# Square and first-order term formation regrouped into fewer, wider matmuls, with PSUM evacuation shared between ScalarE and VectorE; chunked W1 load and later setup and MLP steps

A Trainium2 kernel in raw Bass, reviewed for correctness before it was run.

## The reference

~~~python
import numpy as np
import jax
import jax.numpy as jnp
def _softmax(x, axis=-1):
    return jax.nn.softmax(x, axis=axis)
def _gelu(x):
    return jax.nn.gelu(x, approximate=True)
def _silu(x):
    return jax.nn.silu(x)
def _sigmoid(x):
    return jax.nn.sigmoid(x)
def _layernorm(x, axis=-1, eps=1e-05):
    m = jnp.mean(x, axis=axis, keepdims=True)
    v = jnp.var(x, axis=axis, keepdims=True)
    return (x - m) / jnp.sqrt(v + eps)
def _scatter_add(tgt, idx, src, axis=0):
    return tgt.at[idx].add(src)
def _segment_sum(src, seg, n):
    return jax.ops.segment_sum(src, seg, n)
kernel_name = 'mk_dlrm_tower_d1_rec_r8_53da0d'
def setup_inputs(seed: int=0):
    np.random.seed(seed)
    _w = jnp.asarray
    def _rec_inputs():
        import jax
        import jax.numpy as jnp
        _tk = jax.random.key(seed)
        dense_ctx = jax.random.normal(jax.random.fold_in(_tk, 190), (512, 16), jnp.float32)
        ids = jnp.stack([jax.random.randint(jax.random.fold_in(_tk, 200 + f), (512,), 0, v, jnp.int32) for f, v in enumerate([1250, 1250, 125000, 1250, 12500, 1250, 1000, 12500, 12500, 1250, 1000, 125000, 12500, 1250, 1250, 125000, 125000, 1000, 1250, 1250, 1000, 1000, 1000, 1000, 12500, 1000, 1250, 1000, 1250, 1250, 1250, 1000])], axis=1)
        tbl_0 = 0.05 * jax.random.normal(jax.random.fold_in(_tk, 500 + 0), (1250, 32), jnp.float32)
        tbl_1 = 0.05 * jax.random.normal(jax.random.fold_in(_tk, 500 + 1), (1250, 32), jnp.float32)
        tbl_2 = 0.05 * jax.random.normal(jax.random.fold_in(_tk, 500 + 2), (125000, 32), jnp.float32)
        tbl_3 = 0.05 * jax.random.normal(jax.random.fold_in(_tk, 500 + 3), (1250, 32), jnp.float32)
        tbl_4 = 0.05 * jax.random.normal(jax.random.fold_in(_tk, 500 + 4), (12500, 32), jnp.float32)
        tbl_5 = 0.05 * jax.random.normal(jax.random.fold_in(_tk, 500 + 5), (1250, 32), jnp.float32)
        tbl_6 = 0.05 * jax.random.normal(jax.random.fold_in(_tk, 500 + 6), (1000, 32), jnp.float32)
        tbl_7 = 0.05 * jax.random.normal(jax.random.fold_in(_tk, 500 + 7), (12500, 32), jnp.float32)
        tbl_8 = 0.05 * jax.random.normal(jax.random.fold_in(_tk, 500 + 8), (12500, 32), jnp.float32)
        tbl_9 = 0.05 * jax.random.normal(jax.random.fold_in(_tk, 500 + 9), (1250, 32), jnp.float32)
        tbl_10 = 0.05 * jax.random.normal(jax.random.fold_in(_tk, 500 + 10), (1000, 32), jnp.float32)
        tbl_11 = 0.05 * jax.random.normal(jax.random.fold_in(_tk, 500 + 11), (125000, 32), jnp.float32)
        tbl_12 = 0.05 * jax.random.normal(jax.random.fold_in(_tk, 500 + 12), (12500, 32), jnp.float32)
        tbl_13 = 0.05 * jax.random.normal(jax.random.fold_in(_tk, 500 + 13), (1250, 32), jnp.float32)
        tbl_14 = 0.05 * jax.random.normal(jax.random.fold_in(_tk, 500 + 14), (1250, 32), jnp.float32)
        tbl_15 = 0.05 * jax.random.normal(jax.random.fold_in(_tk, 500 + 15), (125000, 32), jnp.float32)
        tbl_16 = 0.05 * jax.random.normal(jax.random.fold_in(_tk, 500 + 16), (125000, 32), jnp.float32)
        tbl_17 = 0.05 * jax.random.normal(jax.random.fold_in(_tk, 500 + 17), (1000, 32), jnp.float32)
        tbl_18 = 0.05 * jax.random.normal(jax.random.fold_in(_tk, 500 + 18), (1250, 32), jnp.float32)
        tbl_19 = 0.05 * jax.random.normal(jax.random.fold_in(_tk, 500 + 19), (1250, 32), jnp.float32)
        tbl_20 = 0.05 * jax.random.normal(jax.random.fold_in(_tk, 500 + 20), (1000, 32), jnp.float32)
        tbl_21 = 0.05 * jax.random.normal(jax.random.fold_in(_tk, 500 + 21), (1000, 32), jnp.float32)
        tbl_22 = 0.05 * jax.random.normal(jax.random.fold_in(_tk, 500 + 22), (1000, 32), jnp.float32)
        tbl_23 = 0.05 * jax.random.normal(jax.random.fold_in(_tk, 500 + 23), (1000, 32), jnp.float32)
        tbl_24 = 0.05 * jax.random.normal(jax.random.fold_in(_tk, 500 + 24), (12500, 32), jnp.float32)
        tbl_25 = 0.05 * jax.random.normal(jax.random.fold_in(_tk, 500 + 25), (1000, 32), jnp.float32)
        tbl_26 = 0.05 * jax.random.normal(jax.random.fold_in(_tk, 500 + 26), (1250, 32), jnp.float32)
        tbl_27 = 0.05 * jax.random.normal(jax.random.fold_in(_tk, 500 + 27), (1000, 32), jnp.float32)
        tbl_28 = 0.05 * jax.random.normal(jax.random.fold_in(_tk, 500 + 28), (1250, 32), jnp.float32)
        tbl_29 = 0.05 * jax.random.normal(jax.random.fold_in(_tk, 500 + 29), (1250, 32), jnp.float32)
        tbl_30 = 0.05 * jax.random.normal(jax.random.fold_in(_tk, 500 + 30), (1250, 32), jnp.float32)
        tbl_31 = 0.05 * jax.random.normal(jax.random.fold_in(_tk, 500 + 31), (1000, 32), jnp.float32)
        _rk = jax.random.fold_in(_tk, 7)
        W_top1 = 0.0606339 * jax.random.normal(jax.random.fold_in(_tk, 801), (272, 512), jnp.float32)
        W_top2 = 0.0441942 * jax.random.normal(jax.random.fold_in(_tk, 802), (512, 256), jnp.float32)
        W_top3 = 0.0625 * jax.random.normal(jax.random.fold_in(_tk, 803), (256, 1), jnp.float32)
        b_top1 = jnp.zeros((512,), jnp.float32)
        b_top2 = jnp.zeros((256,), jnp.float32)
        return (dense_ctx, ids, tbl_0, tbl_1, tbl_2, tbl_3, tbl_4, tbl_5, tbl_6, tbl_7, tbl_8, tbl_9, tbl_10, tbl_11, tbl_12, tbl_13, tbl_14, tbl_15, tbl_16, tbl_17, tbl_18, tbl_19, tbl_20, tbl_21, tbl_22, tbl_23, tbl_24, tbl_25, tbl_26, tbl_27, tbl_28, tbl_29, tbl_30, tbl_31, W_top1, b_top1, W_top2, b_top2, W_top3)
    dense_ctx, ids, tbl_0, tbl_1, tbl_2, tbl_3, tbl_4, tbl_5, tbl_6, tbl_7, tbl_8, tbl_9, tbl_10, tbl_11, tbl_12, tbl_13, tbl_14, tbl_15, tbl_16, tbl_17, tbl_18, tbl_19, tbl_20, tbl_21, tbl_22, tbl_23, tbl_24, tbl_25, tbl_26, tbl_27, tbl_28, tbl_29, tbl_30, tbl_31, W_top1, b_top1, W_top2, b_top2, W_top3 = _rec_inputs()
    def _L0_rec_setup():
        import jax, jax.numpy as jnp
        import numpy as np
        B, N, K = (256, 32, 32)
        CIN_SIZE = [128, 128]
        key = jax.random.key(seed)
        k1, k2, k3 = jax.random.split(key, 3)
        inputs = jax.random.normal(k1, (B, N, K), dtype=jnp.float32)
        W0 = jax.random.normal(k2, (N * N, CIN_SIZE[0]), dtype=jnp.float32) * 0.04
        W1 = jax.random.normal(k3, (N * CIN_SIZE[0], CIN_SIZE[1]), dtype=jnp.float32) * 0.02
        return {'inputs': inputs, 'W0': W0, 'W1': W1}
    _L0_rec_all = _L0_rec_setup()
    _L0_rec_in = {k: v for k, v in _L0_rec_all.items() if k in ('W0', 'W1')}
    del _L0_rec_all
    return {'dense_ctx': dense_ctx, 'ids': ids, 'tbl_0': tbl_0, 'tbl_1': tbl_1, 'tbl_2': tbl_2, 'tbl_3': tbl_3, 'tbl_4': tbl_4, 'tbl_5': tbl_5, 'tbl_6': tbl_6, 'tbl_7': tbl_7, 'tbl_8': tbl_8, 'tbl_9': tbl_9, 'tbl_10': tbl_10, 'tbl_11': tbl_11, 'tbl_12': tbl_12, 'tbl_13': tbl_13, 'tbl_14': tbl_14, 'tbl_15': tbl_15, 'tbl_16': tbl_16, 'tbl_17': tbl_17, 'tbl_18': tbl_18, 'tbl_19': tbl_19, 'tbl_20': tbl_20, 'tbl_21': tbl_21, 'tbl_22': tbl_22, 'tbl_23': tbl_23, 'tbl_24': tbl_24, 'tbl_25': tbl_25, 'tbl_26': tbl_26, 'tbl_27': tbl_27, 'tbl_28': tbl_28, 'tbl_29': tbl_29, 'tbl_30': tbl_30, 'tbl_31': tbl_31, 'W_top1': W_top1, 'b_top1': b_top1, 'W_top2': W_top2, 'b_top2': b_top2, 'W_top3': W_top3, 'L0_rec_W0': _L0_rec_in['W0'], 'L0_rec_W1': _L0_rec_in['W1']}
def reference(dense_ctx, ids, tbl_0, tbl_1, tbl_2, tbl_3, tbl_4, tbl_5, tbl_6, tbl_7, tbl_8, tbl_9, tbl_10, tbl_11, tbl_12, tbl_13, tbl_14, tbl_15, tbl_16, tbl_17, tbl_18, tbl_19, tbl_20, tbl_21, tbl_22, tbl_23, tbl_24, tbl_25, tbl_26, tbl_27, tbl_28, tbl_29, tbl_30, tbl_31, W_top1, b_top1, W_top2, b_top2, W_top3, L0_rec_W0, L0_rec_W1):
    import jax
    import jax.numpy as jnp
    def _L0_rec_ref(inputs, W0, W1):
        import jax, jax.numpy as jnp
        import numpy as np
        B, N, K = (256, 32, 32)
        CIN_SIZE = [128, 128]
        b, n, k = inputs.shape
        x = inputs
        res = []
        for W in (W0, W1):
            prev = x.shape[1]
            z = jnp.einsum('bhd,bmd->bhmd', inputs, x).reshape(b, n * prev, k)
            x = jnp.einsum('bpd,pj->bjd', z, W)
            res.append(x)
        out = jnp.sum(jnp.concatenate(res, axis=1), axis=-1)
        return out
    e = jnp.stack([tbl_0[ids[:, 0]], tbl_1[ids[:, 1]], tbl_2[ids[:, 2]], tbl_3[ids[:, 3]], tbl_4[ids[:, 4]], tbl_5[ids[:, 5]], tbl_6[ids[:, 6]], tbl_7[ids[:, 7]], tbl_8[ids[:, 8]], tbl_9[ids[:, 9]], tbl_10[ids[:, 10]], tbl_11[ids[:, 11]], tbl_12[ids[:, 12]], tbl_13[ids[:, 13]], tbl_14[ids[:, 14]], tbl_15[ids[:, 15]], tbl_16[ids[:, 16]], tbl_17[ids[:, 17]], tbl_18[ids[:, 18]], tbl_19[ids[:, 19]], tbl_20[ids[:, 20]], tbl_21[ids[:, 21]], tbl_22[ids[:, 22]], tbl_23[ids[:, 23]], tbl_24[ids[:, 24]], tbl_25[ids[:, 25]], tbl_26[ids[:, 26]], tbl_27[ids[:, 27]], tbl_28[ids[:, 28]], tbl_29[ids[:, 29]], tbl_30[ids[:, 30]], tbl_31[ids[:, 31]]], axis=1)
    z = _L0_rec_ref(e, L0_rec_W0, L0_rec_W1)
    z = z.reshape(z.shape[0], -1)
    h = jnp.concatenate([z, dense_ctx], axis=1)
    h = jnp.maximum(h @ W_top1 + b_top1, 0.0)
    h = jnp.maximum(h @ W_top2 + b_top2, 0.0)
    y = h @ W_top3
    return y
_drawn_inputs = setup_inputs
def setup_inputs(seed=0):
    import zlib
    import numpy as np
    out = dict(_drawn_inputs(seed))
    spreads = {'b_top1': (0.0, 0.1), 'b_top2': (0.0, 0.1)}
    factors = {'tbl_0': 5.001,
     'tbl_1': 4.933,
     'tbl_2': 4.979,
     'tbl_3': 5.139,
     'tbl_4': 5.186,
     'tbl_5': 4.967,
     'tbl_6': 5.068,
     'tbl_7': 5.0,
     'tbl_8': 5.08,
     'tbl_9': 5.007,
     'tbl_10': 4.504,
     'tbl_11': 5.243,
     'tbl_12': 5.213,
     'tbl_13': 4.728,
     'tbl_14': 4.902,
     'tbl_15': 5.003,
     'tbl_16': 5.232,
     'tbl_17': 4.996,
     'tbl_18': 5.367,
     'tbl_19': 5.516,
     'tbl_20': 4.609,
     'tbl_21': 4.688,
     'tbl_22': 5.22,
     'tbl_23': 4.831,
     'tbl_24': 5.094,
     'tbl_25': 5.125,
     'tbl_26': 4.712,
     'tbl_27': 4.919,
     'tbl_28': 5.306,
     'tbl_29': 5.272,
     'tbl_30': 4.82,
     'tbl_31': 4.544,
     'L0_rec_W1': 8.0}
    for name, (base, spread) in spreads.items():
        noise = np.random.default_rng([zlib.crc32(name.encode()), seed]).standard_normal(out[name].shape)
        drawn = base * np.exp(spread * noise) if base else spread * noise
        out[name] = jnp.asarray(drawn.astype(out[name].dtype))
    for name, factor in factors.items():
        out[name] = (out[name] * factor).astype(out[name].dtype)
    return out
~~~

## The kernel before

This version passed the check below.

~~~python
import concourse.bass as bass
from concourse import mybir
from contextlib import ExitStack
P = 128
F = 32
D = 32
C = 128
HALF = F // 2
ROT = HALF // 2
PAIRS = HALF * (HALF - 1) // 2
EXT = HALF + ROT
Q = P // D
BB = P // Q
UB = 8
UNITS = BB // UB
GB = 4
HJ = F // 4
BANK = 512
EMB_RING = 2
def build(nc, ids, tables, W0, W1, W_top1, b_top1, W_top2, b_top2, W_top3, dense, identity, out, scratch):
    fp32, i32 = mybir.dt.float32, mybir.dt.int32
    ALU, ACT = mybir.AluOpType, mybir.ActivationFunctionType
    B = ids.shape[0]
    TILES = B // P
    NX = dense.shape[1]
    H1, H2 = W_top1.shape[1], W_top2.shape[1]
    M1, M2 = H1 // P, H2 // P
    ctx = ExitStack()
    with ctx:
        def sb(name, shape, dt=fp32):
            return ctx.enter_context(nc.sbuf_tensor(name, shape, dt))
        def sem(name):
            return ctx.enter_context(nc.semaphore(name))
        def view(handle, offset, dims, part=None):
            whole = handle[tuple(slice(None) for _ in handle.shape)] if part is None else \
                handle[(slice(*part),) + tuple(slice(None) for _ in handle.shape[1:])]
            return bass.AP(whole.tensor, whole.offset + offset, [list(whole.ap[0])] + dims)
        idx = sb("idx", [P, TILES, F], i32)
        emb = sb("emb", [P, EMB_RING, F * D])
        ET = sb("ET", [P, 2, EXT, BB])
        z = sb("z", [P, 2, UB, 2 * PAIRS])
        z2 = sb("z2", [P, 2, UB, 2 * F])
        E = sb("E", [P, 2, UB, Q * F])
        tri = sb("tri", [P, 2, F, P])
        tsg = sb("tsg", [P, 2, HJ, P])
        V = sb("V", [P, 2, F, C])
        VS = sb("VS", [P, HJ, C])
        W0g = sb("W0g", [P, HJ, C])
        w0 = sb("w0", [P, F * F // P, C])
        w1 = sb("w1", [P, F, C])
        w0T = sb("w0T", [P, F * F])
        w0sym = sb("w0sym", [P, 2, HALF, EXT])
        w0pair = sb("w0pair", [P, 2, PAIRS])
        w0x = sb("w0x", [P, 2, HALF, HALF])
        corr1 = sb("corr1", [P, HALF, C])
        corr2 = sb("corr2", [P, HALF, C])
        corrS = sb("corrS", [P, HJ, C])
        ident = sb("ident", [P, P])
        dense_in = sb("dense_in", [P, TILES, NX])
        denseT = sb("denseT", [NX, B])
        wt1 = sb("wt1", [P, 2, H1])
        wt1d = sb("wt1d", [NX, H1])
        wt2 = sb("wt2", [P, M1, H2])
        wt3 = sb("wt3", [P, M2])
        bt1 = sb("bt1", [P, M1])
        bt2 = sb("bt2", [P, M2])
        x = sb("x", [P, 2, P])
        xd = sb("xd", [NX, P])
        h1 = sb("h1", [P, M1, P])
        h2 = sb("h2", [P, M2, P])
        yrow = sb("yrow", [1, B])
        cross = tri
        def bank(name):
            return ctx.enter_context(nc.psum_tensor(name, [P, BANK], fp32))
        pair_ps = [[bank(f"pair{s}_{c}") for c in range(2)] for s in range(2)]
        sg_ps = [bank(f"sg_{c}") for c in range(2)]
        acc_ps = bank("acc")
        hid_ps = bank("hid")
        setup_ps = [pair_ps[0][0], pair_ps[0][1], pair_ps[1][0], pair_ps[1][1], sg_ps[0], sg_ps[1]]
        ids_loaded = sem("ids_loaded")
        w0_loaded = sem("w0_loaded")
        ident_loaded = sem("ident_loaded")
        w1_loaded = [sem(f"w1_loaded{s}") for s in range(2)]
        small_loaded = sem("small_loaded")
        dense_loaded = sem("dense_loaded")
        gathered = [sem(f"gathered{i}") for i in range(EMB_RING)]
        setup_mm = sem("setup_mm")
        setup_act = sem("setup_act")
        setup_dve = sem("setup_dve")
        w0sym_ready = sem("w0sym_ready")
        w0prep_ready = sem("w0prep_ready")
        corrS_zero = sem("corrS_zero")
        E_zero = sem("E_zero")
        cross_stored = [sem(f"cross_stored{s}") for s in range(2)]
        corr_loaded = [sem(f"corr_loaded{s}") for s in range(2)]
        v_half = sem("v_half")
        vs_ready = sem("vs_ready")
        et_ready = sem("et_ready")
        z_ready = sem("z_ready")
        e_ready = sem("e_ready")
        t_formed = sem("t_formed")
        t_act = sem("t_act")
        t_dve = sem("t_dve")
        acc_ready = sem("acc_ready")
        x_ready = sem("x_ready")
        h1_mm = sem("h1_mm")
        h1_ready = sem("h1_ready")
        h2_mm = sem("h2_mm")
        h2_ready = sem("h2_ready")
        y_mm = sem("y_mm")
        y_ready = sem("y_ready")
        y_stored = sem("y_stored")
        N_W0T = F * F // BANK
        N_DENSE = N_W0T
        N_CROSS = N_DENSE + 1
        WPB = BANK // C
        CROSS_BANKS = 2 * 2 * HALF // WPB
        N_MAIN = N_CROSS + CROSS_BANKS
        N_SQ = N_MAIN + 2 * F // WPB
        N_SETUP = N_SQ + HJ // WPB
        def act_banks(n):
            return n // 2 + 1
        def dve_banks(n):
            return (n + 1) // 2
        def cross_bank(s, r, w):
            return N_CROSS + (s * 2 + r) * (HALF // WPB) + w
        SMALL = 7
        CORR_DMAS = 2 * ROT + 2
        block = ctx.enter_context(nc.Block())
        @block.sync
        def _(sp):
            sp.dma_start(idx[:, :, :], ids.rearrange("(t p) f -> p t f", p=P)).then_inc(ids_loaded, 16)
            sp.dma_start(w0[:, :, :], W0.rearrange("(t p) c -> p t c", p=P)).then_inc(w0_loaded, 16)
            sp.dma_start(ident[:, :], identity).then_inc(ident_loaded, 16)
            for s in range(2):
                sp.dma_start(w1[:, s * HALF:(s + 1) * HALF, :],
                             W1.rearrange("(h m) j -> m h j", m=C)[:, s * HALF:(s + 1) * HALF, :]).then_inc(w1_loaded[s], 16)
            for t in range(TILES):
                sp.dma_start(dense_in[:, t, :],
                             dense[t * P:(t + 1) * P, :].rearrange("(q b) n -> b q n", q=Q)).then_inc(dense_loaded, 16)
            for j in range(4):
                sp.dma_start(W0g[32 * j:32 * j + F, :, :],
                             W0.rearrange("(f j h) c -> j f h c", j=4, h=HJ)[j]).then_inc(small_loaded, 16)
            sp.dma_start(wt1[:, :, :], W_top1[0:2 * C, :].rearrange("(k p) n -> p k n", p=P)).then_inc(small_loaded, 16)
            sp.dma_start(wt1d[:, :], W_top1[2 * C:2 * C + NX, :]).then_inc(small_loaded, 16)
            sp.dma_start(wt2[:, :, :], W_top2.rearrange("(k p) n -> p k n", p=P)).then_inc(small_loaded, 16)
            sp.dma_start(wt3[:, :], W_top3).then_inc(small_loaded, 16)
            sp.dma_start(bt1[:, :], b_top1).then_inc(small_loaded, 16)
            sp.dma_start(bt2[:, :], b_top2).then_inc(small_loaded, 16)
            for s in range(2):
                for r in range(2):
                    sp.wait_ge(setup_act, act_banks(cross_bank(s, r, HALF // WPB - 1)))
                    sp.wait_ge(setup_dve, dve_banks(cross_bank(s, r, HALF // WPB - 1)))
                    rows = scratch[s][r * ROT:(r + 1) * ROT, :, :, :].rearrange("o t w j -> (o t) w j")
                    src = view(cross, (s * 2 + r) * HALF * C, [[C, HALF], [1, C]])
                    sp.dma_start(rows[:, 0:HALF, :], src).then_inc(cross_stored[s], 16)
                    sp.dma_start(rows[:, HALF:EXT, :], view(cross, (s * 2 + r) * HALF * C, [[C, ROT], [1, C]]))\
                      .then_inc(cross_stored[s], 16)
                    if r == 0:
                        again = scratch[s][HALF:EXT, :, :, :].rearrange("o t w j -> (o t) w j")
                        sp.dma_start(again[:, 0:HALF, :], src).then_inc(cross_stored[s], 16)
            so, st, sw = HALF * EXT * C, EXT * C, C
            for s in range(2):
                sp.wait_ge(cross_stored[s], 16 * 5)
                if s == 0:
                    sp.wait_ge(corrS_zero, 1)
                else:
                    sp.wait_ge(v_half, 2)
                whole = scratch[s][:, :, :, :]
                for k in range(1, ROT + 1):
                    n = HALF if k < ROT else ROT
                    part = (k - 1) * HALF
                    for dst, off in ((corr1, k * so), (corr2, k * sw)):
                        sp.dma_start(dst[part:part + n, :, :],
                                     bass.AP(whole.tensor, off, [[so + sw, n], [st, HALF], [1, C]]))\
                          .then_inc(corr_loaded[s], 16)
                for jj in range(2):
                    j = 2 * (1 - s) + jj
                    sp.dma_start(corrS[32 * j + s * HALF:32 * j + s * HALF + HALF, :, :],
                                 bass.AP(whole.tensor, jj * HJ * st, [[so + sw, HALF], [st, HJ], [1, C]]))\
                      .then_inc(corr_loaded[s], 16)
            sp.wait_ge(y_ready, TILES)
            sp.dma_start(out.rearrange("b o -> o b"), yrow[0:1, :]).then_inc(y_stored, 16)
            sp.wait_ge(y_stored, 16)
        @block.gpsimd
        def _(pool):
            pool.wait_ge(ids_loaded, 16)
            for t in range(TILES):
                if t >= EMB_RING:
                    pool.wait_ge(et_ready, t - EMB_RING + 1)
                for f in range(F):
                    pool.indirect_dma_start(
                        out=emb[:, t % EMB_RING, f * D:(f + 1) * D], out_offset=None, in_=tables[f][:, :],
                        in_offset=bass.IndirectOffsetOnAxis(ap=idx[:, t, f:f + 1], axis=0),
                    ).then_inc(gathered[t % EMB_RING], 16)
        @block.scalar
        def _(act):
            def setup_copy(n, dst, rows=P):
                act.wait_ge(setup_mm, n + 1)
                nc.scalar.copy(dst, setup_ps[n % 6][0:rows, :]).then_inc(setup_act, 1)
            def spread(u, ring, count):
                for q in range(Q):
                    lo, hi = q * D, (q + 1) * D
                    nc.scalar.copy(view(E, ring * UB * Q * F + q * F, [[Q * F, UB], [HALF, 2], [1, HALF]], (lo, hi)),
                                   view(ET, u * UB, [[1, UB], [EXT * BB, 2], [BB, HALF]], (lo, hi)))
                nc.scalar.copy(view(z2, ring * UB * 2 * F + F, [[2 * F, UB], [HALF, 2], [1, HALF]]),
                               view(ET, u * UB, [[1, UB], [EXT * BB, 2], [BB, HALF]])).then_inc(e_ready, 1)
            def empty(u, c, group):
                col = (u * UB + c * GB) * Q
                act.wait_ge(t_formed, group)
                nc.scalar.copy(view(tri, col, [[1, GB * Q], [P, F]], (0, PAIRS)),
                               view(pair_ps[0][c], 0, [[F, GB * Q], [1, F]], (0, PAIRS)))
                nc.scalar.copy(view(tsg, col, [[HJ * P, 2], [1, GB * Q], [P, HJ]]),
                               view(sg_ps[c], 0, [[GB * Q * HJ, 2], [HJ, GB * Q], [1, HJ]])).then_inc(t_act, 1)
            def mlp_input(t):
                act.wait_ge(acc_ready, t + 1)
                nc.scalar.copy(xd[:, :], denseT[:, bass.ts(t, P)])
                nc.scalar.copy(x[:, :, :], acc_ps[:, 0:2 * P].rearrange("p (k b) -> p k b", k=2)).then_inc(x_ready, 1)
            def mlp_hidden1(t):
                act.wait_ge(h1_mm, t + 1)
                for m in range(M1):
                    last = nc.scalar.activation(h1[:, m, :], hid_ps[:, m * P:(m + 1) * P], ACT.Relu, bias=bt1[:, m:m + 1])
                last.then_inc(h1_ready, 1)
            def mlp_hidden2(t):
                act.wait_ge(h2_mm, t + 1)
                for m in range(M2):
                    last = nc.scalar.activation(h2[:, m, :], acc_ps[:, (2 + m) * P:(3 + m) * P], ACT.Relu, bias=bt2[:, m:m + 1])
                last.then_inc(h2_ready, 1)
            def mlp_output(t):
                act.wait_ge(y_mm, t + 1)
                nc.scalar.copy(yrow[0:1, bass.ts(t, P)].rearrange("o (q b) -> o b q", q=Q),
                               hid_ps[0:1, 0:P].rearrange("o (b q) -> o b q", q=Q)).then_inc(y_ready, 1)
            def tile(t, first):
                act.wait_ge(et_ready, t + 1)
                for u in range(UNITS):
                    if not (first and u < 2):
                        act.wait_ge(t_formed, 2 * (t * UNITS + u) - 2)
                    spread(u, u % 2, None)
                    if not first:
                        if u == 1:
                            mlp_input(t - 1)
                        if u == 3:
                            mlp_hidden1(t - 1)
                    if u >= 1:
                        for c in range(2):
                            empty(u - 1, c, 2 * (t * UNITS + u - 1) + c + 1)
                if not first:
                    mlp_hidden2(t - 1)
                for c in range(2):
                    empty(UNITS - 1, c, 2 * (t * UNITS + UNITS - 1) + c + 1)
                if not first:
                    mlp_output(t - 1)
            setup_copy(0, w0T[:, 0:BANK])
            setup_copy(N_DENSE, denseT[:, :], NX)
            for n in range(N_CROSS, N_MAIN):
                if n % 2 == 0:
                    setup_copy(n, view(cross, (n - N_CROSS) * BANK, [[1, BANK]]))
            for n in range(N_MAIN, N_SQ):
                if n % 2 == 0:
                    setup_copy(n, view(V, (n - N_MAIN) * BANK, [[1, BANK]], (0, PAIRS)), PAIRS)
            for n in range(N_SQ, N_SETUP):
                if n % 2 == 0:
                    setup_copy(n, view(VS, (n - N_SQ) * BANK, [[1, BANK]]))
            act.wait_ge(E_zero, 1)
            for s in range(2):
                act.wait_ge(cross_stored[s], 16 * 5)
            act.wait_ge(small_loaded, 16 * (SMALL + 3))
            tile(0, True)
            with act.Fori(1, TILES) as t:
                tile(t, False)
            mlp_input(TILES - 1)
            mlp_hidden1(TILES - 1)
            mlp_hidden2(TILES - 1)
            mlp_output(TILES - 1)
        @block.vector
        def _(dve):
            def setup_copy(n, dst, rows=P):
                dve.wait_ge(setup_mm, n + 1)
                nc.vector.tensor_copy(dst, setup_ps[n % 6][0:rows, :]).then_inc(setup_dve, 1)
            def add_corrections(s):
                own = V[0:PAIRS, s, (1 - s) * HALF:(2 - s) * HALF, :]
                dve.wait_ge(corr_loaded[s], 16 * CORR_DMAS)
                for n, corr in enumerate((corr1, corr2)):
                    nc.vector.tensor_tensor(own, own, corr[0:PAIRS, :, :], ALU.add).then_inc(v_half, 1)
                    dve.wait_ge(v_half, 2 * s + n + 1)
            def transpose_tile(t, slot, gathers):
                dve.wait_ge(gathered[slot], gathers)
                for s in range(2):
                    nc.vector.transpose(view(ET, s * EXT * BB, [[1, HALF * BB]]), emb[:, slot, s * HALF * D:(s + 1) * HALF * D])
                    last = nc.vector.transpose(view(ET, (s * EXT + HALF) * BB, [[1, ROT * BB]]),
                                               emb[:, slot, s * HALF * D:(s * HALF + ROT) * D])
                last.then_inc(et_ready, 1)
                dve.wait_ge(et_ready, t + 1)
            def products(u, ring):
                o = u * UB
                for s in range(2):
                    nc.vector.tensor_tensor(
                        view(z, ring * UB * 2 * PAIRS + s * PAIRS, [[2 * PAIRS, UB], [HALF, ROT - 1], [1, HALF]]),
                        view(ET, s * EXT * BB + o, [[1, UB], [0, ROT - 1], [BB, HALF]]),
                        view(ET, s * EXT * BB + BB + o, [[1, UB], [BB, ROT - 1], [BB, HALF]]), ALU.mult)
                nc.vector.tensor_tensor(
                    view(z, ring * UB * 2 * PAIRS + HALF * (ROT - 1), [[2 * PAIRS, UB], [PAIRS, 2], [1, ROT]]),
                    view(ET, o, [[1, UB], [EXT * BB, 2], [BB, ROT]]),
                    view(ET, ROT * BB + o, [[1, UB], [EXT * BB, 2], [BB, ROT]]), ALU.mult)
                e = view(ET, o, [[1, UB], [EXT * BB, 2], [BB, HALF]])
                nc.vector.tensor_tensor(view(z2, ring * UB * 2 * F, [[2 * F, UB], [HALF, 2], [1, HALF]]),
                                        e, e, ALU.mult).then_inc(z_ready, 1)
            def empty(u, c, group):
                col = (u * UB + c * GB) * Q
                dve.wait_ge(t_formed, group)
                nc.vector.tensor_copy(view(tri, F * P + col, [[1, GB * Q], [P, F]], (0, PAIRS)),
                                      view(pair_ps[1][c], 0, [[F, GB * Q], [1, F]], (0, PAIRS))).then_inc(t_dve, 1)
            def tile(t, slot, gathers, first):
                if not first:
                    dve.wait_ge(e_ready, t * UNITS)
                transpose_tile(t, slot, gathers)
                for u in range(UNITS):
                    if not (first and u < 2):
                        dve.wait_ge(t_formed, 2 * (t * UNITS + u) - 2)
                    products(u, u % 2)
                    if u >= 1:
                        for c in range(2):
                            empty(u - 1, c, 2 * (t * UNITS + u - 1) + c + 1)
                for c in range(2):
                    empty(UNITS - 1, c, 2 * (t * UNITS + UNITS - 1) + c + 1)
            nc.vector.memset(E[:, :, :, :], 0.0).then_inc(E_zero, 1)
            nc.vector.memset(corrS[:, :, :], 0.0).then_inc(corrS_zero, 1)
            setup_copy(1, w0T[:, BANK:2 * BANK])
            dve.wait_ge(setup_act, 1)
            dve.wait_ge(setup_dve, 1)
            for s in range(2):
                o = s * HALF * (F + 1)
                nc.vector.tensor_tensor(w0x[:, s, :, :],
                                        view(w0T, s * HALF * F + (1 - s) * HALF, [[F, HALF], [1, HALF]]),
                                        view(w0T, (1 - s) * HALF * F + s * HALF, [[1, HALF], [F, HALF]]), ALU.add)
                for q0, q1 in ((0, HALF), (HALF, EXT)):
                    n = q1 - q0
                    last = nc.vector.tensor_tensor(w0sym[:, s, :, q0:q1], view(w0T, o, [[F, HALF], [1, n]]),
                                                   view(w0T, o, [[1, HALF], [F, n]]), ALU.add)
            last.then_inc(w0sym_ready, 1)
            dve.wait_ge(w0sym_ready, 1)
            for s in range(2):
                nc.vector.tensor_copy(view(w0pair, s * PAIRS, [[HALF, ROT - 1], [1, HALF]]),
                                      view(w0sym, s * HALF * EXT + 1, [[1, ROT - 1], [EXT + 1, HALF]]))
                last = nc.vector.tensor_copy(view(w0pair, s * PAIRS + HALF * (ROT - 1), [[1, ROT]]),
                                             view(w0sym, s * HALF * EXT + ROT, [[EXT + 1, ROT]]))
            last.then_inc(w0prep_ready, 1)
            for n in range(N_CROSS, N_MAIN):
                if n % 2 == 1:
                    setup_copy(n, view(cross, (n - N_CROSS) * BANK, [[1, BANK]]))
            for n in range(N_MAIN, N_SQ):
                if n % 2 == 1:
                    setup_copy(n, view(V, (n - N_MAIN) * BANK, [[1, BANK]], (0, PAIRS)), PAIRS)
            for n in range(N_SQ, N_SETUP):
                if n % 2 == 1:
                    setup_copy(n, view(VS, (n - N_SQ) * BANK, [[1, BANK]]))
            dve.wait_ge(setup_act, act_banks(N_SETUP - 1))
            dve.wait_ge(setup_dve, dve_banks(N_SETUP - 1))
            for s in range(2):
                dve.wait_ge(cross_stored[s], 16 * 5)
            add_corrections(0)
            tile(0, 0, 16 * F, True)
            add_corrections(1)
            nc.vector.tensor_tensor(VS[:, :, :], VS[:, :, :], corrS[:, :, :], ALU.add).then_inc(vs_ready, 1)
            tile(1, 1, 16 * F, False)
            with dve.Fori(1, TILES // EMB_RING) as i:
                for slot in range(EMB_RING):
                    tile(i * EMB_RING + slot, slot, (i + 1) * (16 * F), False)
        @block.tensor
        def _(pe):
            def setup_bank(n):
                if n >= 6:
                    if n % 2 == 0:
                        pe.wait_ge(setup_act, act_banks(n - 6))
                    else:
                        pe.wait_ge(setup_dve, dve_banks(n - 6))
                return setup_ps[n % 6]
            def form(u, t, first):
                ring = u % 2
                pe.wait_ge(z_ready, t * UNITS + u + 1)
                pe.wait_ge(e_ready, t * UNITS + u + 1)
                for c in range(2):
                    if not (first and u == 0):
                        pe.wait_ge(t_act, 2 * (t * UNITS + u) + c - 1)
                        pe.wait_ge(t_dve, 2 * (t * UNITS + u) + c - 1)
                    for b in range(GB):
                        bb = c * GB + b
                        for s in range(2):
                            nc.tensor.matmul(pair_ps[s][c][0:PAIRS, b * Q * F:(b + 1) * Q * F],
                                             z[:, ring, bb, s * PAIRS:(s + 1) * PAIRS], E[:, ring, bb, :],
                                             start=True, stop=True)
                    for b in range(GB):
                        bb = c * GB + b
                        for g in range(2):
                            for j in range(4):
                                o = (g * GB + b) * Q * HJ
                                last = nc.tensor.matmul(
                                    sg_ps[c][32 * j:32 * j + F, o:o + Q * HJ], z2[:, ring, bb, g * F:(g + 1) * F],
                                    view(E, (ring * UB + bb) * Q * F + j * HJ, [[F, Q], [1, HJ]]), start=True, stop=True)
                    last.then_inc(t_formed, 1)
            def contract(t, wait_v, between):
                pe.wait_ge(t_act, 2 * UNITS * (t + 1))
                pe.wait_ge(t_dve, 2 * UNITS * (t + 1))
                if wait_v:
                    pe.wait_ge(v_half, 2)
                for s in range(2):
                    if wait_v and s == 1:
                        pe.wait_ge(v_half, 4)
                    for h in range(F):
                        nc.tensor.matmul(acc_ps[:, P:2 * P], V[0:PAIRS, s, h, :], tri[0:PAIRS, s, h, :],
                                         start=(s == 0 and h == 0), stop=False)
                    if s == 0 and between:
                        between()
                if wait_v:
                    pe.wait_ge(vs_ready, 1)
                for h in range(HJ):
                    nc.tensor.matmul(acc_ps[:, P:2 * P], VS[:, h, :], tsg[:, 0, h, :], start=False, stop=(h == HJ - 1))
                for h in range(HJ):
                    last = nc.tensor.matmul(acc_ps[:, 0:P], W0g[:, h, :], tsg[:, 1, h, :], start=(h == 0), stop=(h == HJ - 1))
                last.then_inc(acc_ready, 1)
            def mlp1(t):
                pe.wait_ge(x_ready, t + 1)
                for m in range(M1):
                    o = hid_ps[:, m * P:(m + 1) * P]
                    for k in range(2):
                        nc.tensor.matmul(o, wt1[:, k, m * P:(m + 1) * P], x[:, k, :], start=(k == 0), stop=False)
                    last = nc.tensor.matmul(o, wt1d[:, m * P:(m + 1) * P], xd[:, :], start=False, stop=True)
                last.then_inc(h1_mm, 1)
            def mlp2(t):
                pe.wait_ge(h1_ready, t + 1)
                for m in range(M2):
                    for k in range(M1):
                        last = nc.tensor.matmul(acc_ps[:, (2 + m) * P:(3 + m) * P], wt2[:, k, m * P:(m + 1) * P],
                                                h1[:, k, :], start=(k == 0), stop=(k == M1 - 1))
                last.then_inc(h2_mm, 1)
            def mlp3(t):
                pe.wait_ge(h2_ready, t + 1)
                for k in range(M2):
                    last = nc.tensor.matmul(hid_ps[0:1, 0:P], wt3[:, k:k + 1], h2[:, k, :], start=(k == 0), stop=(k == M2 - 1))
                last.then_inc(y_mm, 1)
            pe.wait_ge(ident_loaded, 16)
            pe.wait_ge(w0_loaded, 16)
            for n in range(N_W0T):
                for i in range(BANK // P):
                    last = nc.tensor.transpose(setup_ps[n][:, i * P:(i + 1) * P], w0[:, n * (BANK // P) + i, :], ident[:, :])
                last.then_inc(setup_mm, 1)
            pe.wait_ge(dense_loaded, 16 * TILES)
            for t in range(TILES):
                last = nc.tensor.transpose(setup_ps[N_DENSE][0:NX, t * P:(t + 1) * P], dense_in[:, t, :], ident[:, :])
            last.then_inc(setup_mm, 1)
            pe.wait_ge(w0prep_ready, 1)
            for s in range(2):
                pe.wait_ge(w1_loaded[s], 16)
                for r in range(2):
                    for w in range(HALF // WPB):
                        n = cross_bank(s, r, w)
                        nc.tensor.matmul(setup_bank(n)[:, :], w0x[:, s, r * ROT:(r + 1) * ROT, :].rearrange("m o t -> m (o t)"),
                                         w1[:, s * HALF + w * WPB:s * HALF + (w + 1) * WPB, :].rearrange("m w j -> m (w j)"),
                                         start=True, stop=True).then_inc(setup_mm, 1)
            for s in range(2):
                for h in range(F // WPB):
                    n = N_MAIN + s * (F // WPB) + h
                    nc.tensor.matmul(setup_bank(n)[0:PAIRS, :], w0pair[:, s, :],
                                     w1[:, h * WPB:(h + 1) * WPB, :].rearrange("m w j -> m (w j)"),
                                     start=True, stop=True).then_inc(setup_mm, 1)
            for i in range(HJ // WPB):
                ps = setup_bank(N_SQ + i)
                for j in range(4):
                    h = j * HJ + i * WPB
                    last = nc.tensor.matmul(ps[32 * j:32 * j + F, :], w0T[:, 0:F * F:F + 1],
                                            w1[:, h:h + WPB, :].rearrange("m w j -> m (w j)"), start=True, stop=True)
                last.then_inc(setup_mm, 1)
            pe.wait_ge(setup_act, act_banks(N_SETUP - 1))
            pe.wait_ge(setup_dve, dve_banks(N_SETUP - 1))
            pe.wait_ge(small_loaded, 16 * (SMALL + 3))
            for u in range(UNITS):
                form(u, 0, True)
            contract(0, True, None)
            with pe.Fori(1, TILES) as t:
                form(0, t, False)
                form(1, t, False)
                mlp1(t - 1)
                form(2, t, False)
                form(3, t, False)
                mlp2(t - 1)
                contract(t, False, lambda: mlp3(t - 1))
            mlp1(TILES - 1)
            mlp2(TILES - 1)
            mlp3(TILES - 1)
def kernel(**inputs):
    import numpy as np
    import concourse.bacc as bacc
    from concourse.bass_utils import run_bass_kernel_spmd
    nc = bacc.Bacc("TRN2", target_bir_lowering=False, num_devices=1)
    arrays = {}
    def given(name, array):
        array = np.ascontiguousarray(array)
        arrays[name] = array
        return nc.dram_tensor(name, array.shape, mybir.dt.from_np(array.dtype), kind="ExternalInput").ap()
    ids = given("ids_in", inputs["ids"])
    tables = [given(f"tbl_{f}_in", inputs[f"tbl_{f}"]) for f in range(F)]
    by_partition = {name: np.asarray(inputs[name]).reshape(-1, P).T for name in ("b_top1", "b_top2", "W_top3")}
    args = [given(name + "_in", by_partition.get(name, inputs[name])) for name in
            ("L0_rec_W0", "L0_rec_W1", "W_top1", "b_top1", "W_top2", "b_top2", "W_top3", "dense_ctx")]
    identity = given("identity_in", np.eye(P, dtype=np.float32))
    out = nc.dram_tensor("out_y", (ids.shape[0], 1), mybir.dt.float32, kind="ExternalOutput").ap()
    scratch = [nc.dram_tensor(f"cross_scratch{s}", (EXT, HALF, EXT, C), mybir.dt.float32, kind="Internal").ap()
               for s in range(2)]
    build(nc, ids, tables, *args, identity, out, scratch)
    result = run_bass_kernel_spmd(nc, [arrays], core_ids=[0])
    return result.results[0]["out_y"]
~~~

## The change

The square and first-order terms are formed with half as many matmuls: each one streams 64 columns (four samples by half of the fields), and the four PSUM quadrants hold (group, half) instead of four field blocks. Partition-shifting copies then rebuild the 128-row `tsg` layout. The new block order is `H_OF_BLOCK`, and `W0g`, `VS` and `corrS` are permuted to match. Evacuation of the `sg` banks is split three to one between ScalarE and VectorE. W1 arrives in eight pieces so that setup matmuls start earlier, and the first correction and the second hidden layer's activation move later to remove stalls.

~~~diff
--- before.py
+++ after.py
@@ -14,8 +14,9 @@
 UB = 8
 UNITS = BB // UB
 GB = 4
 HJ = F // 4
+H_OF_BLOCK = [0, HALF, HJ, HALF + HJ]
 BANK = 512
 EMB_RING = 2
 def build(nc, ids, tables, W0, W1, W_top1, b_top1, W_top2, b_top2, W_top3, dense, identity, out, scratch):
     fp32, i32 = mybir.dt.float32, mybir.dt.int32
@@ -76,12 +77,15 @@
         sg_ps = [bank(f"sg_{c}") for c in range(2)]
         acc_ps = bank("acc")
         hid_ps = bank("hid")
         setup_ps = [pair_ps[0][0], pair_ps[0][1], pair_ps[1][0], pair_ps[1][1], sg_ps[0], sg_ps[1]]
+        def sg_copy(g, part, c, col):
+            return (view(tsg, g * HJ * P + col, [[1, GB * Q], [P, HJ]], (64 * part, 64 * part + 64)),
+                    view(sg_ps[c], part * HJ, [[HALF, GB * Q], [1, HJ]], (64 * g, 64 * g + 64)))
         ids_loaded = sem("ids_loaded")
         w0_loaded = sem("w0_loaded")
         ident_loaded = sem("ident_loaded")
-        w1_loaded = [sem(f"w1_loaded{s}") for s in range(2)]
+        w1_loaded = [sem(f"w1_loaded{n}") for n in range(F * C // BANK)]
         small_loaded = sem("small_loaded")
         dense_loaded = sem("dense_loaded")
         gathered = [sem(f"gathered{i}") for i in range(EMB_RING)]
         setup_mm = sem("setup_mm")
@@ -131,17 +135,17 @@
         def _(sp):
             sp.dma_start(idx[:, :, :], ids.rearrange("(t p) f -> p t f", p=P)).then_inc(ids_loaded, 16)
             sp.dma_start(w0[:, :, :], W0.rearrange("(t p) c -> p t c", p=P)).then_inc(w0_loaded, 16)
             sp.dma_start(ident[:, :], identity).then_inc(ident_loaded, 16)
-            for s in range(2):
-                sp.dma_start(w1[:, s * HALF:(s + 1) * HALF, :],
-                             W1.rearrange("(h m) j -> m h j", m=C)[:, s * HALF:(s + 1) * HALF, :]).then_inc(w1_loaded[s], 16)
+            for n in range(2 * HALF // WPB):
+                sp.dma_start(w1[:, n * WPB:(n + 1) * WPB, :],
+                             W1.rearrange("(h m) j -> m h j", m=C)[:, n * WPB:(n + 1) * WPB, :]).then_inc(w1_loaded[n], 16)
             for t in range(TILES):
                 sp.dma_start(dense_in[:, t, :],
                              dense[t * P:(t + 1) * P, :].rearrange("(q b) n -> b q n", q=Q)).then_inc(dense_loaded, 16)
-            for j in range(4):
+            for j, h in enumerate(H_OF_BLOCK):
                 sp.dma_start(W0g[32 * j:32 * j + F, :, :],
-                             W0.rearrange("(f j h) c -> j f h c", j=4, h=HJ)[j]).then_inc(small_loaded, 16)
+                             W0.rearrange("(f h) c -> f h c", h=F)[:, h:h + HJ, :]).then_inc(small_loaded, 16)
             sp.dma_start(wt1[:, :, :], W_top1[0:2 * C, :].rearrange("(k p) n -> p k n", p=P)).then_inc(small_loaded, 16)
             sp.dma_start(wt1d[:, :], W_top1[2 * C:2 * C + NX, :]).then_inc(small_loaded, 16)
             sp.dma_start(wt2[:, :, :], W_top2.rearrange("(k p) n -> p k n", p=P)).then_inc(small_loaded, 16)
             sp.dma_start(wt3[:, :], W_top3).then_inc(small_loaded, 16)
@@ -174,9 +178,9 @@
                         sp.dma_start(dst[part:part + n, :, :],
                                      bass.AP(whole.tensor, off, [[so + sw, n], [st, HALF], [1, C]]))\
                           .then_inc(corr_loaded[s], 16)
                 for jj in range(2):
-                    j = 2 * (1 - s) + jj
+                    j = 2 * jj + 1 - s
                     sp.dma_start(corrS[32 * j + s * HALF:32 * j + s * HALF + HALF, :, :],
                                  bass.AP(whole.tensor, jj * HJ * st, [[so + sw, HALF], [st, HJ], [1, C]]))\
                       .then_inc(corr_loaded[s], 16)
             sp.wait_ge(y_ready, TILES)
@@ -207,12 +211,12 @@
                                view(ET, u * UB, [[1, UB], [EXT * BB, 2], [BB, HALF]])).then_inc(e_ready, 1)
             def empty(u, c, group):
                 col = (u * UB + c * GB) * Q
                 act.wait_ge(t_formed, group)
+                for g, part in ((0, 0), (0, 1), (1, 0)):
+                    nc.scalar.copy(*sg_copy(g, part, c, col))
                 nc.scalar.copy(view(tri, col, [[1, GB * Q], [P, F]], (0, PAIRS)),
-                               view(pair_ps[0][c], 0, [[F, GB * Q], [1, F]], (0, PAIRS)))
-                nc.scalar.copy(view(tsg, col, [[HJ * P, 2], [1, GB * Q], [P, HJ]]),
-                               view(sg_ps[c], 0, [[GB * Q * HJ, 2], [HJ, GB * Q], [1, HJ]])).then_inc(t_act, 1)
+                               view(pair_ps[0][c], 0, [[F, GB * Q], [1, F]], (0, PAIRS))).then_inc(t_act, 1)
             def mlp_input(t):
                 act.wait_ge(acc_ready, t + 1)
                 nc.scalar.copy(xd[:, :], denseT[:, bass.ts(t, P)])
                 nc.scalar.copy(x[:, :, :], acc_ps[:, 0:2 * P].rearrange("p (k b) -> p k b", k=2)).then_inc(x_ready, 1)
@@ -243,13 +247,12 @@
                             mlp_hidden1(t - 1)
                     if u >= 1:
                         for c in range(2):
                             empty(u - 1, c, 2 * (t * UNITS + u - 1) + c + 1)
-                if not first:
-                    mlp_hidden2(t - 1)
                 for c in range(2):
                     empty(UNITS - 1, c, 2 * (t * UNITS + UNITS - 1) + c + 1)
                 if not first:
+                    mlp_hidden2(t - 1)
                     mlp_output(t - 1)
             setup_copy(0, w0T[:, 0:BANK])
             setup_copy(N_DENSE, denseT[:, :], NX)
             for n in range(N_CROSS, N_MAIN):
@@ -307,8 +310,9 @@
                                         e, e, ALU.mult).then_inc(z_ready, 1)
             def empty(u, c, group):
                 col = (u * UB + c * GB) * Q
                 dve.wait_ge(t_formed, group)
+                nc.vector.tensor_copy(*sg_copy(1, 1, c, col))
                 nc.vector.tensor_copy(view(tri, F * P + col, [[1, GB * Q], [P, F]], (0, PAIRS)),
                                       view(pair_ps[1][c], 0, [[F, GB * Q], [1, F]], (0, PAIRS))).then_inc(t_dve, 1)
             def tile(t, slot, gathers, first):
                 if not first:
@@ -317,8 +321,10 @@
                 for u in range(UNITS):
                     if not (first and u < 2):
                         dve.wait_ge(t_formed, 2 * (t * UNITS + u) - 2)
                     products(u, u % 2)
+                    if first and u == 3:
+                        add_corrections(0)
                     if u >= 1:
                         for c in range(2):
                             empty(u - 1, c, 2 * (t * UNITS + u - 1) + c + 1)
                 for c in range(2):
@@ -357,9 +363,8 @@
             dve.wait_ge(setup_act, act_banks(N_SETUP - 1))
             dve.wait_ge(setup_dve, dve_banks(N_SETUP - 1))
             for s in range(2):
                 dve.wait_ge(cross_stored[s], 16 * 5)
-            add_corrections(0)
             tile(0, 0, 16 * F, True)
             add_corrections(1)
             nc.vector.tensor_tensor(VS[:, :, :], VS[:, :, :], corrS[:, :, :], ALU.add).then_inc(vs_ready, 1)
             tile(1, 1, 16 * F, False)
@@ -391,13 +396,14 @@
                                              start=True, stop=True)
                     for b in range(GB):
                         bb = c * GB + b
                         for g in range(2):
-                            for j in range(4):
-                                o = (g * GB + b) * Q * HJ
+                            for half in range(2):
+                                row = 32 * (2 * g + half)
                                 last = nc.tensor.matmul(
-                                    sg_ps[c][32 * j:32 * j + F, o:o + Q * HJ], z2[:, ring, bb, g * F:(g + 1) * F],
-                                    view(E, (ring * UB + bb) * Q * F + j * HJ, [[F, Q], [1, HJ]]), start=True, stop=True)
+                                    sg_ps[c][row:row + F, b * Q * HALF:(b + 1) * Q * HALF], z2[:, ring, bb, g * F:(g + 1) * F],
+                                    view(E, (ring * UB + bb) * Q * F + half * HALF, [[F, Q], [1, HALF]]),
+                                    start=True, stop=True)
                     last.then_inc(t_formed, 1)
             def contract(t, wait_v, between):
                 pe.wait_ge(t_act, 2 * UNITS * (t + 1))
                 pe.wait_ge(t_dve, 2 * UNITS * (t + 1))
@@ -449,12 +455,13 @@
                 last = nc.tensor.transpose(setup_ps[N_DENSE][0:NX, t * P:(t + 1) * P], dense_in[:, t, :], ident[:, :])
             last.then_inc(setup_mm, 1)
             pe.wait_ge(w0prep_ready, 1)
             for s in range(2):
-                pe.wait_ge(w1_loaded[s], 16)
                 for r in range(2):
                     for w in range(HALF // WPB):
                         n = cross_bank(s, r, w)
+                        if r == 0:
+                            pe.wait_ge(w1_loaded[s * (HALF // WPB) + w], 16)
                         nc.tensor.matmul(setup_bank(n)[:, :], w0x[:, s, r * ROT:(r + 1) * ROT, :].rearrange("m o t -> m (o t)"),
                                          w1[:, s * HALF + w * WPB:s * HALF + (w + 1) * WPB, :].rearrange("m w j -> m (w j)"),
                                          start=True, stop=True).then_inc(setup_mm, 1)
             for s in range(2):
@@ -465,9 +472,9 @@
                                      start=True, stop=True).then_inc(setup_mm, 1)
             for i in range(HJ // WPB):
                 ps = setup_bank(N_SQ + i)
                 for j in range(4):
-                    h = j * HJ + i * WPB
+                    h = H_OF_BLOCK[j] + i * WPB
                     last = nc.tensor.matmul(ps[32 * j:32 * j + F, :], w0T[:, 0:F * F:F + 1],
                                             w1[:, h:h + WPB, :].rearrange("m w j -> m (w j)"), start=True, stop=True)
                 last.then_inc(setup_mm, 1)
             pe.wait_ge(setup_act, act_banks(N_SETUP - 1))
~~~

## The check

The check is the build for the chip, then a run in the instruction-level simulator with its race detector on. The run must end, and the outputs must be finite and agree with the reference within bounds. The ways it can end:

A. it passes
B. a data race: two accesses to the same memory (SBUF, PSUM or DRAM) that nothing orders, a PSUM bank conflict among them
C. a semaphore race: a wait that different increments can meet, or an increment or clear that is not ordered with a wait and can change what the wait sees
D. deadlock or hang: instructions wait on each other for ever, whether the build finds the cycle, the simulator stops, or the run times out
E. NaN or inf turns up in an output or on the way
F. wrong values: finite, but they differ from the reference by more than the check allows
G. a read of memory that was never written or still holds another tile's data, or an access out of bounds
H. the build refuses the kernel: no space, an operand or instruction that the hardware rules do not allow, or a check of the builder such as low-precision accumulation
I. the chip stops the program with an error

## The review, before the run

**Layout of the regrouped terms.** The matmul writes rows `32 * (2 * g + half)` and columns `b*64 + q*16 + h'`. `sg_copy` moves PSUM rows 64g..64g+63, columns `part*8 + hj`, to `tsg` rows 64·part..64·part+63. SBUF block j = 2·part + half therefore holds h = 16·half + 8·part, which is 0, 16, 8, 24. That equals `H_OF_BLOCK`.
- `W0g` and `VS` index through the same list.
- `corrS` needs h = 16(1−s) + 8jj, which is block `2 * jj + 1 - s`. Correct for all four cases.
- Source and destination patterns are both (16, 8). The four copies cover all of `tsg`, and every PSUM byte they read has been written.
- A 64-row copy between bases 0 and 64 looks legal.

**W1 chunks.** There are eight semaphores and eight DMAs. The r == 0 waits cover chunks s·4 + w, so all eight have been waited for before the main and square matmuls. Safe.

**`small_loaded`.** Four plus six DMAs give 160, and the wait is 16·10. Safe.

**Moved `add_corrections(0)`.** It waits for 18 DMAs that SP issues after `cross_stored[0]` and `corrS_zero`. Neither depends on tile 0. PE still waits for `v_half` 2 and 4, and SP for 2. No cycle.

**`tsg` and `sg_ps` reuse.** `form` waits for both `t_act` and `t_dve` at k−1 for group k. `contract` waits for both at 8(t+1). The increments sit on the last copy of each in-order engine. VectorE's new write of `tsg[64:128, 1]` touches no bytes that ScalarE writes. Safe by address.

**PSUM by bank, `sg_ps[c]`.** Once setup was done, ScalarE used to be its only reader. Now ScalarE copies (1,0) and VectorE copies (1,1). Both read partitions 64–127 of one bank after the same `t_formed` wait, with nothing between them. The Trainium skill's PSUM page counts two different engines on one bank and quadrant as a collision, reads against reads included. ScalarE's order, with two g=0 copies first, only makes overlap less likely. It is not an ordering.

**PSUM by bank, `acc_ps`: the least trusted place.** One 2 KiB bank holds the contraction result in columns 0–255 and the second hidden layer in columns 256–511. Before the change, `mlp_hidden2(t - 1)` came ahead of the last two `empty` calls. `pe.wait_ge(t_act, 2 * UNITS * (t + 1))` in `contract` therefore also proved that ScalarE had finished reading columns 256–511.

Now the order is `empty(UNITS - 1, ...)` and then `mlp_hidden2(t - 1)`. Take t = 1. ScalarE's last `empty` brings `t_act` to 16, and `t_dve` reaches 16 too. PE may then start the 32 matmuls of s = 0 into `acc_ps[:, P:2 * P]`. In the same interval ScalarE, whose `h2_mm` wait is already met or nearly so, runs two Relu activations out of `acc_ps[:, (2 + m) * P:(3 + m) * P]`.

PE's next wait on ScalarE is `h2_ready` in `mlp3`, which `between()` calls only after those 32 matmuls. No semaphore separates the PE writes from the ScalarE reads in the same bank and all four quadrants.

The columns differ, and `start=True` clears only the written bits, so the values would survive in an address-only model. As a bank access it is an unordered write against a read. The timing also makes overlap probable, because the same ScalarE completion releases both sides. The old code kept each bank to one engine at a time everywhere, so the old pass is no evidence that this is tolerated.

**Deadlock after the move.** `mlp2(t-1)` precedes `contract(t)` on PE, and `mlp3` waits for `h2_ready` after ScalarE's empties are done. No cycle.

**Numerics.** Same fp32 sums, regrouped.

Chances: A 0.19, B 0.73, C 0.01, D 0.01, E 0.01, F 0.02, G 0.01, H 0.02, I 0.00.

Forecast: B.

## The result

The version failed with a data race.

~~~text
PsumBankConflict: PSUM bank conflict (core 0): Activation READ(sg_0) and the earlier DVE READ(sg_0) both use PSUM bank 4, partitions 64-95, and nothing orders them: the earlier instruction is DVE instruction #43 and engine Activation is only synchronized with DVE instructions through #38. Two engines may not access one 2048-byte PSUM bank within the same 32-partition quadrant at the same time, reads included and whether or not their bytes overlap (here partitions 64-127 on DVE and 64-127 on Activation): the bank is one single-ported RAM per partition and the hardware does not arbitrate. On trn2 the NEFF runs to completion and NRT reports TRAINIUM_NC_ERROR_TYPE_PSUM_COLLISION (NRT_EXEC_COMPLETED_WITH_ERR, code 1004), a colliding read can return corrupted data and a colliding Activation or DVE write is mostly dropped; measured for every pairing of a PE write, an Activation read or write and a DVE read or write in one block, clean across quadrants and across banks. Order the two with a semaphore wait, or put them on different banks. (neuron-cc's scheduler fences such pairs, in a pass concourse does not run; Tile serializes the accesses to each PSUM bank.)
Prior Instruction I-856 : DVE TensorCopy wait:S[t_formed]>=1 out=[dt.float32@tsg_set+132096:[[2048, 64], [1, 16], [128, 8]]] in=[dt.float32@sg_0_set+32776:[[512, 64], [16, 16], [1, 8]]] 
Current Instruction I-585 : ACT TensorCopy out=[dt.float32@tsg_set+1024:[[2048, 64], [1, 16], [128, 8]]] in=[dt.float32@sg_0_set+32768:[[512, 64], [16, 16], [1, 8]]] 
~~~

## The repair

A later version passed the same check. Against the failing version:

~~~diff
--- before.py
+++ after.py
@@ -212,8 +212,8 @@
             def empty(u, c, group):
                 col = (u * UB + c * GB) * Q
                 act.wait_ge(t_formed, group)
-                for g, part in ((0, 0), (0, 1), (1, 0)):
-                    nc.scalar.copy(*sg_copy(g, part, c, col))
+                for part in range(2):
+                    nc.scalar.copy(*sg_copy(0, part, c, col))
                 nc.scalar.copy(view(tri, col, [[1, GB * Q], [P, F]], (0, PAIRS)),
                                view(pair_ps[0][c], 0, [[F, GB * Q], [1, F]], (0, PAIRS))).then_inc(t_act, 1)
             def mlp_input(t):
@@ -228,7 +228,7 @@
             def mlp_hidden2(t):
                 act.wait_ge(h2_mm, t + 1)
                 for m in range(M2):
-                    last = nc.scalar.activation(h2[:, m, :], acc_ps[:, (2 + m) * P:(3 + m) * P], ACT.Relu, bias=bt2[:, m:m + 1])
+                    last = nc.scalar.activation(h2[:, m, :], hid_ps[:, m * P:(m + 1) * P], ACT.Relu, bias=bt2[:, m:m + 1])
                 last.then_inc(h2_ready, 1)
             def mlp_output(t):
                 act.wait_ge(y_mm, t + 1)
@@ -311,7 +311,8 @@
             def empty(u, c, group):
                 col = (u * UB + c * GB) * Q
                 dve.wait_ge(t_formed, group)
-                nc.vector.tensor_copy(*sg_copy(1, 1, c, col))
+                for part in range(2):
+                    nc.vector.tensor_copy(*sg_copy(1, part, c, col))
                 nc.vector.tensor_copy(view(tri, F * P + col, [[1, GB * Q], [P, F]], (0, PAIRS)),
                                       view(pair_ps[1][c], 0, [[F, GB * Q], [1, F]], (0, PAIRS))).then_inc(t_dve, 1)
             def tile(t, slot, gathers, first):
@@ -436,7 +437,7 @@
                 pe.wait_ge(h1_ready, t + 1)
                 for m in range(M2):
                     for k in range(M1):
-                        last = nc.tensor.matmul(acc_ps[:, (2 + m) * P:(3 + m) * P], wt2[:, k, m * P:(m + 1) * P],
+                        last = nc.tensor.matmul(hid_ps[:, m * P:(m + 1) * P], wt2[:, k, m * P:(m + 1) * P],
                                                 h1[:, k, :], start=(k == 0), stop=(k == M1 - 1))
                 last.then_inc(h2_mm, 1)
             def mlp3(t):
~~~

## Which parts matter

Each of these was run through the same check:

- only the part of the repair at lines 215 to 216 (from `for g, part in ((0, 0), (0, 1), (1, 0)):`) of the failing version: read memory that it had not written, or went out of bounds ("RuntimeError: Attempt to read data for sbuf tensor tsg (id: 13) accessed memory that's partially uninitialized")
- the repair without its part at lines 231 to 231 (from `last = nc.scalar.activation(h2[:, m, :], acc_ps[:, (2 + m) * P:(3 + m)`) of the failing version: read memory that it had not written, or went out of bounds ("RuntimeError: Attempt to read data for psum tensor acc (id: 7) accessed memory that's uninitialized")
- the repair without its part at lines 314 to 314 (from `nc.vector.tensor_copy(*sg_copy(1, 1, c, col))`) of the failing version: read memory that it had not written, or went out of bounds ("RuntimeError: Attempt to read data for sbuf tensor tsg (id: 13) accessed memory that's partially uninitialized")
- the repair without its part at lines 439 to 439 (from `last = nc.tensor.matmul(acc_ps[:, (2 + m) * P:(3 + m) * P], wt2[:, k, `) of the failing version: gave wrong values ("output 0 (512, 1): relative error 1.819e+00 (under 2e-2 is asked for); farthest at (389, 0): 1.0980393886566162 for -0.8720183372497559")
- only the part of the repair at lines 231 to 231 (from `last = nc.scalar.activation(h2[:, m, :], acc_ps[:, (2 + m) * P:(3 + m)`) of the failing version: failed with a data race, as before
- only the part of the repair at lines 314 to 314 (from `nc.vector.tensor_copy(*sg_copy(1, 1, c, col))`) of the failing version: failed with a data race, as before

## Why

**The lines at fault.** `sg_copy(g, part, c, col)` reads PSUM partitions 64·g to 64·g+63 of `sg_ps[c]`. In that read, the value of `part` selects only columns (`part * HJ`). ScalarE's loop `for g, part in ((0, 0), (0, 1), (1, 0)):` and VectorE's `nc.vector.tensor_copy(*sg_copy(1, 1, c, col))` therefore both read partitions 64–127 of one bank, at columns 8 apart. Before the change, ScalarE alone read `sg_ps` once setup was done.

**What orders them.** In `empty`, each engine waits only for `t_formed`, which PE increments. PE waits for a group's `t_act` and `t_dve` only after it has raised the `t_formed` that released both readers, so within a group they order neither reader against the other.

**The message, by the numbers.**
- The VectorE instruction waits for `S[t_formed]>=1`. With `group = 2*(t*UNITS+u)+c+1`, that is t = 0, u = 0, c = 0, so `col` is 0.
- The inputs start at 32768 and 32776. 64·512 = 32768 is partition 64 and the extra 8 is `HJ`, so ScalarE is at (1, 0) and VectorE at (1, 1).
- Bank 4 is `sg_0`, allocated after the four `pair` banks.
- In tile 0, VectorE runs the four multiplies of `products(1, ...)` before its first `empty`. If #38 is the last multiply of unit 0, which raises `z_ready`, then #43 is exactly this copy. PE waited for that `z_ready` before it raised `t_formed`, which explains the limit of #38.

**What the repair does.** ScalarE takes both parts of g = 0 (partitions 0–63) and VectorE both parts of g = 1 (partitions 64–127). The readers now share a bank but no quadrant. This is a cure and not a silencing, because the conflict rule is per bank and 32-partition quadrant. `form` still waits for both `t_act` and `t_dve` before PE writes the bank again.

**What the runs decide.**
- With lines 215–216 alone, nobody copies (1, 0), so part of `tsg` is never written; the run reports exactly such a read.
- The repair without line 314 fails the same way.
- With line 314 alone, ScalarE still reads partitions 64–127, and the run still fails with a data race.

The two edits are therefore needed together.

**The other two lines.** Lines 231 and 439 move the second hidden layer from `acc_ps` to `hid_ps`. They play no part in the reported message: line 231 alone leaves a data race. They must go together. Without 231, ScalarE reads columns of `acc` that nothing writes. Without 439, it reads `hid_ps` where the second layer was not put, and the values are wrong.

By the code, they remove a second unordered pair. The change placed `mlp_hidden2(t - 1)` after the last `empty`. From t = 1 on, `contract` can then write `acc_ps[:, P:2 * P]` once `t_act` and `t_dve` reach 8(t+1), while ScalarE may still be reading columns 256–511 of that bank. PE does not wait for `h2_ready` until `mlp3`, after the 32 matmuls of s = 0.

**What stays open.** No run applies lines 215–216 and 314 while leaving both 231 and 439 unrepaired. Whether the checker would have reported the `acc_ps` pair next is not run. The run without 231 keeps that unordered pair, but it stopped on the uninitialised read, so it does not decide the matter either.

## On a chip

Yes, whenever the two reads overlap in time: the Trainium skill's PSUM page reports ScalarE-read with VectorE-read on one bank and quadrant raising `PSUM_COLLISION` (status 1004) and mostly returning wrong data to colliding readers. The code gives both engines the same `t_formed` release and nothing to keep them apart; whether they would overlap on every trip was not run.

## The review in hindsight

The letter was right, and the reported pair is in the review: "Both read partitions 64–127 of one bank after the same `t_formed` wait, with nothing between them." Two steps decided it. One was to read the row range out of `sg_copy` with numbers. The other was to apply the rule per bank and quadrant, where an address check had just called the `tsg` writes safe.

The flaw is in the ranking. The review called `acc_ps` "the least trusted place" and gave it most of the argument. The `sg_ps` pair exists on every group, starting with the first of tile 0. `tile(0, True)` never calls `mlp_hidden2`, so the `acc_ps` pair cannot arise before t = 1. Code order alone showed which would be met first. The `acc_ps` argument agrees with the code, and the repair moves that layer to another bank, but no run isolates it.

## What to carry to other kernels

When PSUM evacuation is split between ScalarE and VectorE, write out the partitions and bank of each copy. Two engines released by the same semaphore, with nothing else ordering them, must not touch the same 32-partition quadrant of one bank, because disjoint columns do not help and reads count too. When a copy moves from one engine to another, move both halves of the edit and check that the copies still cover the destination. When an instruction moves past a semaphore increment, ask which later wait had been relying on it for that bank.
